# A change to a kernel

A Trainium2 kernel in raw Bass. Each change is traced through the code before it is run; then its result is given, and at the end why.

## The inputs

From the reference program:

~~~python
kernel_name = 'mk_adaln_ffn_d2_seqx_r8_e472f6'
~~~

The reference program's inputs, by name, type and shape:

~~~text
x: float32 [32, 128, 128]
cond_1024: float32 [32, 128]
L0_cond_gate_w: float32 [384, 4]
L0_cond_gate_b: float32 [4]
L0_cond_time_w: float32 [128, 8]
L0_cond_time_b: float32 [8]
L0_cond_ew1: float32 [4, 128, 512]
L0_cond_eb1: float32 [4, 512]
L0_cond_ew2: float32 [4, 512, 128]
L0_cond_eb2: float32 [4, 128]
L0_cond_sw1: float32 [128, 512]
L0_cond_sb1: float32 [512]
L0_cond_sw2: float32 [512, 128]
L0_cond_sb2: float32 [128]
L0_ffn_w_router: float32 [128, 8]
L0_ffn_w_gating: float32 [128, 8]
L0_ffn_w_gate: float32 [8, 128, 512]
L0_ffn_w_up: float32 [8, 128, 512]
L0_ffn_w_down: float32 [8, 512, 128]
L1_cond_W_router: float32 [8, 256]
L1_cond_router_bias: float32 [8]
L1_cond_s_w1: float32 [2, 256, 128]
L1_cond_s_w3: float32 [2, 256, 128]
L1_cond_s_w2: float32 [2, 128, 256]
L1_cond_r_w1: float32 [8, 128, 128]
L1_cond_r_w2: float32 [8, 128, 128]
L1_ffn_U1: float32 [128, 32]
L1_ffn_V1: float32 [32, 512]
L1_ffn_b1: float32 [512]
L1_ffn_U2: float32 [512, 32]
L1_ffn_V2: float32 [32, 128]
L1_ffn_b2: float32 [128]
~~~

## The kernel

This version passes the check below. Parts that the changes do not touch are left out, as marked.

~~~python
from contextlib import ExitStack
import concourse.bass as bass
from concourse import mybir
ALU = mybir.AluOpType
ACT = mybir.ActivationFunctionType
F32 = mybir.dt.float32
F32R = mybir.dt.float32r
AX = mybir.AxisListType.X
P = 128
NB = 32
NT = NB * P
BLK = 512
NBLK = NT // BLK
SEG = (0, 42, 86, 128)
LATE = NBLK - 3
LAG = 5
NH = LAG + 1
NS = 4
NG = 3
NZ = 4
NO = 2
WARM = 2
SM = {}
# ... lines 24 to 30 left out
SMALL = _at
SOON = SM["m2"][1]
AW = 1024
BW = 1536
UP = 2048
DN = 1536
FW = 1184
BIG = 3e38
FULL, HALVES = 13, 8
NGRP = FULL + HALVES
NPAIR = 4 * FULL + 2 * HALVES
def group_order():
    full = [(4 * i, 4, i) for i in range(FULL)]
    half = [(4 * FULL + 2 * i, 2, FULL + i) for i in range(HALVES)]
    return [(full if c == "F" else half).pop(0) for c in "HFFFHFHFFHFHFFHFFHFFH"]
GROUPS = group_order()
FRONT = 6
UROW = 1024 + 4
DROW = 1024 + 1 + P
NR = 3
LOW = slice(64, 96)
class Item:
    def __init__(self, kind, blk, ex, f, last):
        self.kind, self.blk, self.ex, self.f, self.last = kind, blk, ex, f, last
        self.cols = GROUPS[blk][1] * P if kind == "G" else BLK
        self.whole = kind == "F" and blk >= LATE and f % 2 == 1
        self.inplace = kind in "AG"
class Order:
    def __init__(self, sem):
        self.sem, self.at = sem, {}
    def add(self, key):
        self.at[key] = len(self.at) + 1
    def of(self, key):
        return self.sem, self.at[key]
# ... lines 65 to 75 left out
    def shared(blk):
        return [Item("S", blk, f // 2, f % 2, False) for f in range(4)]
    def routed(blk):
        return [Item("R", blk, e, 0, e == 7) for e in range(8)]
    def final(blk):
        return [Item("F", blk, 0, f, f == 3) for f in range(4)]
# ... lines 82 to 90 left out
def bc(ap, axis, shape):
    return ap.unsqueeze(axis).to_broadcast(shape)
def build(nc, x_d, small_d, pack_d, wa_d, wb_d, wc_d, wf_d, scr_d, wup_d, wdown_d, out_d):
    with ExitStack() as ctx:
        def sb(name, shape, dt=F32, c=None):
            return (c or ctx).enter_context(nc.sbuf_tensor(name, shape, dt))
        def sem(name):
            return ctx.enter_context(nc.semaphore(name))
        XT = sb("XT", [P, NBLK, BLK])
        XHL = sb("XHL", [P, NBLK, 2, BLK], F32R)
        XH, XL = XHL[:, :, 0, :], XHL[:, :, 1, :]
        XSAMPLE = XT[:, :, :].rearrange("p b n -> p (b n)").rearrange("p (s t) -> p s t", t=P)
# ... lines 103 to 105 left out
        ST = sb("ST", [P, 2, BW])
        CWB = sb("CWB", [P, 2, 4 * BLK])
        HH = sb("HH", [P, NH, BLK], F32R)
        HL = sb("HL", [P, NH, BLK], F32R)
        TMP = sb("TMP", [P, 2, BLK])
        CB = sb("CB", [P, 2, BLK])
        LR = sb("LR", [P, NB, 16])
        TP = sb("TP", [P, NB, 8])
        Gs = sb("Gs", [P, 3, NB])
        Wseg = sb("Wseg", [P, 3, 4])
        WR = sb("WR", [P, 2, 8], F32R)
        RZ = sb("RZ", [P, 2, 224], F32R)
        small4 = sb("small4", [P, 16, 4])
        pairs = sb("pairs", [P, 2, 4, NPAIR])
        WP = sb("WP", [P, NPAIR])
# ... lines 121 to 131 left out
        GX = sb("GX", [P, NR, BLK], F32, actx)
        GHL = sb("GHL", [P, 2, 2, BLK], F32R, actx)
        AC = sb("AC", [P, NB + 4, P], F32, actx)
        WAS = sb("WAS", [P, 2, 2, 512], F32R, actx)
        GWU = sb("GWU", [P, NR, UROW], F32R, actx)
        GWD = sb("GWD", [P, NR, DROW], F32R, actx)
        WM = sb("WM", [P, 2, BLK], F32, actx)
        actx.close()
        Hf = sb("Hf", [P, NS, BLK])
        FOLD = sb("FOLD", [P, 12, 32])
        WBH1 = sb("WBH1", [P, BW], F32R)
        WBL1 = sb("WBL1", [P, BW], F32R)
        WCH = sb("WCH", [P, UP], F32R)
        WCL = sb("WCL", [P, UP], F32R)
        V2S = sb("V2S", [P, P], F32R)
        V1S = sb("V1S", [P, BLK], F32R)
        Sg = sb("Sg", [P, NG, BLK])
        WD = sb("WD", [P, 12, 4, 32], F32R)
        U2S = sb("U2S", [P, 4, 4, 32], F32R)
        PH = sb("PH", [P, BLK], F32R)
        PS = sb("PS", [P, 2, BLK], F32R)
        QS = sb("QS", [P, BLK], F32R)
        ps = [ctx.enter_context(nc.psum_tensor(f"ps{i}", [P, BLK], F32)) for i in range(8)]
        WBH, WBL = [WBH0, WBH1], [WBL0, WBL1]
        U2F = Sg[:, NG - 1, :]
        zb, ob, ab = ps[0:NZ], ps[NZ:NZ + NO], ps[NZ + NO:8]
        def S(name):
            return sm[:, SM[name][0]:SM[name][1]]
        def col(name, i=0):
            a = SM[name][0] + i
            return sm[:, a:a + 1]
# ... lines 163 to 174 left out
        f_u2 = sem("f_u2")
        f_out = [sem(f"f_out{i}") for i in range(NBLK)]
        s_zero = sem("s_zero")
        s_warm = sem("s_warm")
        s_z = sem("s_z")
        s_down = sem("s_down")
        s_small = sem("s_small")
        s_act = sem("s_act")
        s_prod = sem("s_prod")
        s_gated = sem("s_gated")
        s_hi_act, s_hi_dve = sem("s_hi_act"), sem("s_hi_dve")
        s_lo_dve, s_lo_pool = sem("s_lo_dve"), sem("s_lo_pool")
        s_wa_hi, s_wa_lo, s_wa0_lo = sem("s_wa_hi"), sem("s_wa_lo"), sem("s_wa0_lo")
        s_w_hi, s_w_lo, s_u2 = sem("s_w_hi"), sem("s_w_lo"), sem("s_u2")
        s_fold, s_wd = sem("s_fold"), sem("s_wd")
        s_x_hi, s_x_lo0, s_x_lo, s_x_end = sem("s_x_hi"), sem("s_x_lo0"), sem("s_x_lo"), sem("s_x_end")
        s_a_hi, s_a_lo = sem("s_a_hi"), sem("s_a_lo")
        s_g_hi, s_g_lo = sem("s_g_hi"), sem("s_g_lo")
        s_b_hi, s_b_lo = sem("s_b_hi"), sem("s_b_lo")
        s_fin, s_acc = sem("s_fin"), sem("s_acc")
        s_ab, s_ph, s_ps = sem("s_ab"), sem("s_ph"), sem("s_ps")
        s_chain, s_gp, s_ein, s_exp, s_q4, s_tanh = [sem(n) for n in ("s_chain", "s_gp", "s_ein", "s_exp", "s_q4",
                                                                      "s_tanh")]
        s_max = sem("s_max")
        s_gw, s_wr = sem("s_gw"), sem("s_wr")
        s_rz, s_four = sem("s_rz"), sem("s_four")
        s_seg, s_sel, s_pairs, s_index, s_wm = [sem(n) for n in ("s_seg", "s_sel", "s_pairs", "s_index", "s_wm")]
        items = plan()
        slots = len(items) + LAG + 20
        for k, it in enumerate(items):
            if it:
                it.k = k
        real = [it for it in items if it]
        for n, it in enumerate(real):
            it.n = n
        pos = {(it.kind, it.blk, it.ex, it.f): it for it in real}
        downs = {}
        for it in real:
            near = {1: 1, 2: 1, 3: 2}.get(it.f, 0) if it.kind == "G" and it.blk == NGRP - 1 else 0
            it.d = it.k + LAG - near
            downs.setdefault(it.d, []).append(it)
        def done(kind, blk, ex, f):
            return pos[kind, blk, ex, f].d
        t_g = done("G", NGRP - 1, 0, 3)
        t_a = [max(t_g, done("A", b, 0, 3)) for b in range(NBLK)]
        t_b = [done("B", b, 7, 3) for b in range(NBLK)]
        t_c = [done("R", b, 7, 0) for b in range(NBLK)]
        t_f = [done("F", b, 0, 3) for b in range(NBLK)]
        def when(times, after=0):
            return {t + after: b for b, t in enumerate(times)}
        split_a = {t_g + t: b for b, t in enumerate((4, 5, 6, 7, 9, 12, 13, 14))}
        route_a = {t_g + 5: (0,), t_g + 6: (1, 2), t_g + 7: (3,)}
        logit_a = {t + 1: v[-1] // 4 for t, v in route_a.items() if v[-1] % 4 == 3}
        lag_b = [t + (4 if b % 4 == 3 else 5) for b, t in enumerate(t_b)]
        split_b, route_b, logit_b = when(t_b, 2), when(lag_b[:4]), when(lag_b[:4], 1)
        four = {t_g + 16: "A", lag_b[7]: "B"}
        four_copy = {t + 1: v for t, v in four.items()}
        four_turn, four_logit = [{t + i + (v == "B"): v for t, v in four.items()} for i in (2, 3)]
        build_rz = {pos["G", 10, 0, 3].k: "A", pos["B", 0, 2, 0].k + 7: "B"}
        soft_a = {t_g + 8: 0, t_g + 20: 1}
        soft_at = {}
        for t, g in soft_a.items():
            for step, slot in ((0, 0), (2, 2), (3, 2), (4, 3), (5, 3)) if g == 0 else ((0, 0), (2, 2), (3, 3), (4, 4), (5, 5)):
                soft_at.setdefault(t + slot, []).append((g, step))
        exp_a = {t + 1: g for t, g in soft_a.items()}
        pick = [[lag_b[3] + 1 + i for i in (0, 1, 2, 3, 4, 5, 6, 7, 9, 10)],
                [pos["S", 2, 0, 0].k + i for i in (0, 1, 2, 3, 4, 5, 6, 7, 9, 10)]]
        pick_at = {}
        for g in range(2):
            for i, t in enumerate(pick[g]):
                pick_at[t] = g, i
        soft_b = {pick[g][0]: g for g in range(2)}
        turn_step = [6, 7]
        turn_a = {t + turn_step[g]: g for t, g in soft_a.items()}
        turned_a = {t + turn_step[g] + 1: g for t, g in soft_a.items()}
        turn_b, turned_b = {pick[g][8]: g for g in range(2)}, {pick[g][9]: g for g in range(2)}
        low_rank = when(t_c, 1)
        read_q, last_mm, add_y = when(t_f, 1), when(t_f, 5), when(t_f, 6)
        split_wa = {1 + 2 * j: (1 + j // 2, j % 2) for j in range(8)}
        spilled = {}
        for t, (i, h) in split_wa.items():
# ... lines 256 to 316 left out
        def hidden(it):
            if it.kind in "AGF":
                return s_act, it.n + 1
            return (s_gated, n_gated[it.n]) if it.kind == "R" else (s_prod, n_prod[it.n])
        def hidden_place(it):
            return zb[it.z[0] % NZ][:, 0:it.cols] if it.inplace else Hf[:, it.n % NS, :]
        def z_free(z):
            it, j = z_users[z]
            if it.kind == "R":
                return s_gated, n_gated[it.n]
            if it.inplace:
                return lo[it.n]
            return (s_act, it.n + 1) if j == 0 else (s_prod, n_prod[it.n])
        def sg_free(it):
            n = it.n - NG
            while n >= 0:
                if real[n].kind in "BS":
                    return hidden(real[n])
                n -= NG
            return None
# ... lines 337 to 345 left out
        def o_free(u):
            return (s_fin, u + 1) if u < n_units_ab else (s_ps, u - n_units_ab + 1)
# ... lines 348 to 351 left out
        def acc_done(t):
            return s_acc, sum(GROUPS[g][1] for g in range(min(t + 1, NGRP))) + max(0, t + 1 - NGRP)
        def acc_a(b):
            return acc_done(NGRP - 1) if b < FRONT else (s_fin, pos["A", b, 0, 3].u + 1)
        ab_of, ab_done = {}, Order(s_ab)
        small = Order(s_small)
        ph = Order(s_ph)
        w_hi, w_lo = Order(s_w_hi), Order(s_w_lo)
        scr_slots = {}
        for k in range(slots):
# ... lines 362 to 386 left out
            for layer, route, logit, turn, turned in (("A", route_a, logit_a, turn_a, turned_a),
# ... lines 388 to 399 left out
                if k in logit:
                    ab_done.add((layer, 4 * logit[k] + 3 if layer == "A" else logit[k]))
                if k in turned:
                    ab_done.add((layer, "turn", turned[k]))
                    scr_slots[layer, turned[k]] = k
            if k in four:
                ab_of[four[k], "four", 1] = len(ab_of)
                small.add((four[k], "four"))
            if k in four_turn:
                ab_of[four_turn[k], "logits", 1] = len(ab_of)
                small.add((four_turn[k], "logits"))
            if k in four_logit:
                ab_done.add((four_logit[k], 7))
            if k in low_rank:
                ph.add(("P", low_rank[k]))
            if k in read_q:
                ph.add(("Q", read_q[k]))
                ab_done.add(("Q", read_q[k]))
            if k in last_mm:
                ab_of["y", last_mm[k]] = len(ab_of)
                small.add(("y", last_mm[k]))
            if k in add_y:
                ab_done.add(("y", add_y[k]))
            if LAG <= k < len(items) + LAG and items[k - LAG] and items[k - LAG].kind == "F":
                if items[k - LAG].new and items[k - LAG].blk < NBLK - 1:
                    ab_of["Q", items[k - LAG].blk] = len(ab_of)
            if k in split_wb:
                w_hi.add(("B",) + split_wb[k])
                w_lo.add(("B",) + split_wb[k])
            if k in split_wc:
                w_hi.add(("C",) + split_wc[k])
                w_lo.add(("C",) + split_wc[k])
            if k == split_v1:
                w_hi.add("v1")
            if k == split_v2:
                w_hi.add("v2")
        ab_user = {i: key for key, i in ab_of.items()}
        def ab_bank(key):
            return ab[ab_of[key] % 2]
        def ab_free(key):
            user = ab_user[ab_of[key] - 2]
            if user == "gl":
                user = "t"
            if user[0] == "pick":
                user = "B", "turn", user[1]
            if user[1:2] == ("four",):
                return s_four, 1 if user[0] == "A" else 2
            if user[1:2] == ("logits",):
                user = user[0], 7
            if user[:2] == ("A", "half"):
                user = "A", 4 * user[2] + 3
            return ab_done.of(user)
        def out_place(b):
            return CB[:, b % 2, :] if b < NBLK - 2 else Sg[:, b % 2, :]
        def q_bank(b):
            if b == NBLK - 1:
                return ob[(pos["R", b, 7, 0].u + 1) % NO]
            return ab_bank(("Q", b))
        def pick_place(g):
            v = lambda a: a.rearrange("p (t e) -> p t e", e=8)
            return [v(ab_bank(("pick", g))[:, i * 128:i * 128 + 128]) for i in range(3)]
        def ph_free(key):
            before = [k for k, v in ph.at.items() if v == ph.at[key] - 1]
            if not before:
                return None
            return (s_ps, before[0][1] + 1) if before[0][0] == "P" else ab_done.of(before[0])
# ... lines 466 to 474 left out
        def st_split(key):
            if key[0] == "B":
                return w_lo.of(("B", key[1], 2))
            return [w_lo.of(("C", 0, 512)), w_lo.of(("C", 1, 512)), small.of("fold"), w_hi.of("v2")][key[1]]
# ... lines 479 to 489 left out
        def gate_place(b, ex):
            if b % 2:
                return ST[:, ex // 3, ex % 3 * BLK:ex % 3 * BLK + BLK] if ex < 6 else TMP[:, ex - 6, :]
            return CWB[:, ex // 4, (ex % 4) * BLK:(ex % 4) * BLK + BLK]
        stage_a = [ST[:, 0, 0:AW], ST[:, 1, 0:AW], CWB[:, 0, 0:AW], CWB[:, 0, AW:2 * AW], CWB[:, 1, 0:AW]]
        def tokens(it, part):
            return GHL[:, it.blk % 2, part, 0:it.cols] if it.kind == "G" else XHL[:, it.blk, part, :]
        def tokens_loaded(g):
            return f_gx[g % NR], 16 * sum(GROUPS[i][1] for i in range(g % NR, g + 1, NR))
        def up_weights(it, j):
            if it.kind in "AG":
                a = it.f * P
                wh, wl = expert_weights(0 if it.kind == "A" else it.blk % NR + 1, 0)
                return wh[:, a:a + P], wl[:, a:a + P]
            if it.kind == "B":
                a = j * 512 + it.f * P
                return WBH[it.ex % 2][:, a:a + P], WBL[it.ex % 2][:, a:a + P]
            a = it.ex * 512 + j * 256 + it.f * P if it.kind == "S" else 1024 + it.ex * P
            return WCH[:, a:a + P], WCL[:, a:a + P]
        def down_weights(it):
            if it.kind in "AG":
                a = it.f * P
                wh, wl = expert_weights(0 if it.kind == "A" else it.blk % NR + 1, 1)
                return wh[:, a:a + P], wl[:, a:a + P]
            a = 1024 + it.f * P
            return WBH[it.ex % 2][:, a:a + P], WBL[it.ex % 2][:, a:a + P]
        def expert_weights(i, h):
            if i == 0:
                return WAS[:, h, 0, :], WAS[:, h, 1, :]
            w = (GWD if h else GWU)[:, (i - 1) % NR, :]
            return w[:, 0:512], w[:, 512:1024]
        def biases(g):
            return GWU[:, g % NR, 1024:UROW].bitcast(F32)
        def result_bias(g):
            return GWD[:, g % NR, 1024:1025].bitcast(F32)
        def result_mask(g):
            return GWD[:, g % NR, 1025:DROW].bitcast(F32)
        def block_sums(b):
            return AC[:, 4 * b:4 * b + 4, :].rearrange("p s t -> p (s t)")
        def low_weights(it):
            i = 2 * it.ex + it.f if it.kind == "S" else 4 + it.ex
            return (WD[:, i, :, :] if it.kind in "SR" else U2S[:, it.f, :, :]).rearrange("p r c -> p (r c)")
        def sync_program(e):
            e.dma_start(XT[:, 0, :], x_d[:, 0:BLK]).then_inc(f_x[0], 16)
            e.dma_start(stage_a[0][:, 512:AW], wa_d[:, 512:AW]).then_inc(f_wa[1], 16)
            e.dma_start(sm[:, 0:SOON], small_d[:, 0:SOON]).then_inc(f_sm, 16)
            for b in range(1, NBLK):
                e.dma_start(XT[:, b, :], x_d[:, b * BLK:(b + 1) * BLK]).then_inc(f_x[b], 16)
            e.dma_start(stage_a[1], wa_d[:, AW:2 * AW]).then_inc(f_st[1], 16)
            for i in range(2, 5):
# ... lines 540 to 543 left out
            for k in range(slots):
# ... lines 545 to 557 left out
                if k in turned_a:
                    g = turned_a[k]
                    e.wait_ge(*ab_done.of(("A", "turn", g)))
                    e.dma_start(scr_d[0, g], q3[:, 0:P]).then_inc(f_scr[0][g], 16)
                    e.wait_ge(f_scr[0][g], 16)
# ... lines 563 to 609 left out
                if k in fill_b:
                    ex = fill_b[k]
                    slot = ex % 2
                    if ex > 1:
                        i = st_fills[slot].index(("B", ex))
                        e.wait_ge(*st_split(st_fills[slot][i - 1]))
                        if st_fills[slot][i - 1] == ("C", 3):
                            e.wait_ge(*small.of("fold"))
# ... lines 618 to 620 left out
                    else:
                        e.wait_ge(s_wa_lo, 1)
                        e.wait_ge(s_wa0_lo, 1)
                    e.dma_start(ST[:, slot, :], wb_d[ex]).then_inc(f_st[slot], 16)
                if k in turned_b:
                    g = turned_b[k]
                    e.wait_ge(*ab_done.of(("B", "turn", g)))
                    e.dma_start(scr_d[1, g], q3[:, 0:P]).then_inc(f_scr[1][g], 16)
                if k in fill_c:
                    i = fill_c[k]
                    slot = i % 2
                    j = st_fills[slot].index(("C", i))
                    e.wait_ge(*st_split(st_fills[slot][j - 1]))
                    if i < 2:
                        e.dma_start(ST[:, slot, 0:1024], wc_d[:, i * 1024:i * 1024 + 1024]).then_inc(f_st[slot], 16)
                    elif i == 2:
                        e.dma_start(ST[:, slot, 0:DN], wc_d[:, UP:UP + DN]).then_inc(f_st[slot], 16)
                    else:
                        e.dma_start(ST[:, slot, 0:FW], wf_d).then_inc(f_st[slot], 16)
                if k == whole_u2:
                    e.wait_ge(*hidden(pos["S", NBLK - 1, 1, 1]))
                    e.dma_start(U2F, wf_d[:, 544:1056]).then_inc(f_u2, 16)
                if k in add_y:
                    b = add_y[k]
                    e.wait_ge(*ab_done.of(("y", b)))
                    e.dma_start(out_d[:, b * BLK:b * BLK + BLK], out_place(b)).then_inc(f_out[b], 16)
                if LAG <= k < len(items) + LAG and items[k - LAG]:
                    it = items[k - LAG]
                    if it.kind == "B" and it.last and it.blk % 4 == 3 and it.ex < 7:
                        g = it.blk // 4
                        e.wait_ge(s_fin, it.u + 1)
                        src = scr_d[0, g].rearrange("(e t) k -> e (t k)", e=8)[it.ex + 1].partition_broadcast(P)
                        e.dma_start(CWB[:, g, :], src).then_inc(f_cw[g], 16)
            for b in range(NBLK):
                e.wait_ge(f_out[b], 16)
        def indices(engine, g, a, b, most):
            _, v = nc.values_load_multi_w_load_instructions(
                index[0:1, GROUPS[g][2], a:b], engines=(engine,), min_val=0, max_val=most,
                skip_runtime_bounds_check_because="the table counts 32 samples and 4 experts and is clamped")
            return v
        def sources(g):
            return indices(mybir.EngineType.SP, g, 0, GROUPS[g][1], NB - 1) + indices(mybir.EngineType.SP, g, 4, 5, 3)
        def load_tokens(e, g, v):
            for j in range(GROUPS[g][1]):
                e.dma_start(GX[:, g % NR, j * P:j * P + P],
                            XSAMPLE[:, bass.ds(v[j], 1), :].rearrange("p s t -> p (s t)")).then_inc(f_gx[g % NR], 16)
        def load_up(e, g, v):
            e.dma_start(GWU[:, g % NR, :].bitcast(F32),
                        wup_d[bass.ds(v[-1], 1)].rearrange("x p n -> (x p) n")).then_inc(f_gu[g % NR], 16)
        def load_down(e, g, v):
            e.dma_start(GWD[:, g % NR, :].bitcast(F32),
                        wdown_d[bass.ds(v[-1], 1)].rearrange("x p n -> (x p) n")).then_inc(f_gd[g % NR], 16)
        def tensor_program(e):
            e.wait_ge(s_zero, 1)
            for i in range(WARM):
                n = BLK - 64 * i
                mm = e.matmul(ps[NZ - 1][:, 0:n], AC[:, 4 * FRONT, :], block_sums(FRONT)[:, 0:n], start=True, stop=True)
            mm.then_inc(s_warm, 1)
            for k in range(slots):
                if k == g_in:
                    bk = ab_bank("gl")
                    e.wait_ge(s_gp, 1)
                    e.matmul(bk[0:NB, 4:12], sc[:, :], S("tw"), start=True, stop=True)
# ... lines 684 to 686 left out
                    for n, (i, j) in enumerate(terms):
                        mm = e.matmul(bk[0:NB, 0:4], Gs[:, i, :], Wseg[:, j, :], start=n == 0, stop=n == len(terms) - 1)
                    mm.then_inc(s_small, 1)
                if k == g_sort:
                    bk = ab_bank("t")
# ... lines 692 to 694 left out
                    e.matmul(bk[0:NB, 260:264], S("ones")[0:NB, 0:NB], small4[0:NB, 3, :], start=True,
                             stop=True).then_inc(s_small, 1)
                if k == g_table:
                    bk = ab_bank("t")
                    e.wait_ge(s_pairs, 1)
                    for x in range(4):
                        mm = e.matmul(bk[:, 264:264 + NPAIR], S("sample")[0:NB, :], pairs[0:NB, 0, x, :], start=x == 0,
                                      stop=x == 3)
                    mm.then_inc(s_small, 1)
                if k == g_gates:
                    bk = ab_bank("t")
# ... lines 706 to 708 left out
                    for x in range(4):
                        mm = e.matmul(bk[:, 264 + NPAIR:264 + 2 * NPAIR], S("ones")[0:NB, :], pairs[0:NB, 1, x, :],
                                      start=x == 0, stop=x == 3)
                    mm.then_inc(s_small, 1)
                if k == text + 2:
                    e.wait_ge(*ab_free("text"))
                    e.wait_ge(s_gp, 2)
                    e.matmul(ab_bank("text")[:, 0:256], S("ones"), q0[:, 0:256], start=True, stop=True).then_inc(
                        s_small, 1)
                if k in route_a:
                    for b in route_a[k]:
# ... lines 720 to 723 left out
                        for t in range(4):
                            c = (4 * (b % 4) + t) * 16
                            mm = e.matmul(bk[:, c:c + 16], AC[:, 4 * b + t, :], S("rw"), start=True, stop=True)
                        mm.then_inc(s_small, 1)
                if k in turn_a:
                    g = turn_a[k]
                    e.wait_ge(*ab_free(("A", "turn", g)))
                    e.wait_ge(s_q4, 1 + g)
                    e.transpose(ab_bank(("A", "turn", g))[:, 0:P], q4[:, :], S("ident")).then_inc(s_small, 1)
                if k in route_b:
                    b = route_b[k]
# ... lines 735 to 738 left out
                    for t in range(4):
# ... lines 740 to 742 left out
                        mm = e.matmul(bk[:, c], XL[:, b, t * P:t * P + P], wr, start=False, stop=True)
                    mm.then_inc(s_small, 1)
                if k in four:
                    layer = four[k]
# ... lines 747 to 751 left out
                    for q in range(4):
                        w = RZ[:, 0 if layer == "A" else 1, 96 - 32 * q:224 - 32 * q]
                        e.matmul(bk[:, :], w, XH[:, 4 + q, :], start=q == 0, stop=False)
                        mm = e.matmul(bk[:, :], w, XL[:, 4 + q, :], start=False, stop=q == 3)
                    mm.then_inc(s_small, 1)
                if k in four_turn:
                    layer = four_turn[k]
                    bk = ab_bank((layer, "logits", 1))
                    e.wait_ge(*ab_free((layer, "logits", 1)))
                    e.wait_ge(s_four, 1 if layer == "A" else 2)
                    for t in range(4):
                        mm = e.transpose(bk[:, t * P:t * P + P], CB[:, 0, t * P:t * P + P], S("ident"))
                    mm.then_inc(s_small, 1)
                if k in turn_b:
                    g = turn_b[k]
                    e.wait_ge(*ab_free(("B", "turn", g)))
                    e.wait_ge(s_q4, 3 + g)
                    e.transpose(ab_bank(("B", "turn", g))[:, 0:P], q4[:, :], S("ident")).then_inc(s_small, 1)
                if k == fold:
                    bk = ab_bank("fold")
                    e.wait_ge(*ab_free("fold"))
                    e.wait_ge(f_st[0], 16 * st_count["C", 2])
                    e.wait_ge(f_st[1], 16 * st_count["C", 3])
                    for i in range(12):
                        mm = e.matmul(bk[:, i * 32:i * 32 + 32], ST[:, 0, i * P:i * P + P], ST[:, 1, 0:32],
                                      start=True, stop=True)
                    mm.then_inc(s_small, 1)
                if k in last_mm:
                    b = last_mm[k]
                    bk = ab_bank(("y", b))
                    e.wait_ge(*ab_free(("y", b)))
                    e.wait_ge(*ab_done.of(("Q", b)))
                    e.matmul(bk[:, :], V2S[:, :], QS[:, :], start=True, stop=True).then_inc(s_small, 1)
                if k < len(items) and items[k]:
                    up(e, items[k])
                for it in downs.get(k, ()):
                    down(e, it)
        def up(e, it):
            for j, z in enumerate(it.z):
                if z >= NZ:
                    e.wait_ge(*z_free(z - NZ))
                elif z == NZ - 1:
                    e.wait_ge(s_warm, 1)
                if it.kind == "F":
                    if it.f == 0:
                        e.wait_ge(s_ps, it.blk + 1)
                    e.matmul(zb[z % NZ][:, :], V1S[:, it.f * P:it.f * P + P], PS[:, it.blk % 2, :], start=True,
                             stop=True).then_inc(s_z, 1)
                    continue
                o = zb[z % NZ][:, 0:it.cols]
                wh, wl = up_weights(it, j)
# ... lines 803 to 839 left out
                if fresh and it.kind == "S":
                    e.wait_ge(s_b_lo, it.blk + 1)
                e.matmul(o, wh, tokens(it, 1), start=False, stop=True).then_inc(s_z, 1)
        def down(e, it):
            hs, n = it.n % NH, it.cols
            if it.kind in "SRF":
# ... lines 846 to 862 left out
                e.wait_ge(*lo[it.n])
                e.matmul(bk[:, :], w, HL[:, hs, :], start=False, stop=it.last).then_inc(s_down, 1)
                return
            bk = ob[it.u % NO]
# ... lines 867 to 882 left out
            e.wait_ge(*lo[it.n])
            e.matmul(bk[:, 0:n], wh, HL[:, hs, 0:n], start=False, stop=it.last).then_inc(s_down, 1)
        def scalar_program(e):
            e.dma_start(stage_a[0][:, 0:P], wa_d[:, 0:P]).then_inc(f_tile, 16)
# ... lines 887 to 889 left out
            e.wait_ge(f_tile, 16)
            e.activation(WAS[:, 0, 0, 0:P], stage_a[0][:, 0:P], ACT.Copy).then_inc(s_tile_hi, 1)
            e.wait_ge(f_wa[0], 16)
            e.activation(WAS[:, 0, 0, P:512], stage_a[0][:, P:512], ACT.Copy).then_inc(s_wa_hi, 1)
            e.wait_ge(f_wa[1], 16)
            e.activation(WAS[:, 1, 0, :], stage_a[0][:, 512:AW], ACT.Copy).then_inc(s_wa_hi, 1)
            e.wait_ge(f_sm, 16)
            e.activation(sc[:, :], S("cond"), ACT.Tanh, scale=0.5).then_inc(s_tanh, 1)
            e.activation(Wseg[:, 0, :], S("gw")[:, 0:4], ACT.Copy, scale=1.0 / 128).then_inc(s_gw, 1)
            e.activation(Wseg[:, 1:3, :].rearrange("p k e -> p (k e)"), S("gw")[:, 4:12], ACT.Copy,
                         scale=1.0 / 86).then_inc(s_gw, 1)
            for k in range(slots):
# ... lines 902 to 904 left out
                if k == split_x4:
                    e.wait_ge(f_x[4], 16)
                    e.wait_ge(s_x_hi, 4)
                    e.activation(XH[:, 4, :], XT[:, 4, :], ACT.Copy).then_inc(s_x_hi, 1)
                if k in split_a:
                    b = split_a[k]
                    e.wait_ge(*acc_a(b))
                    e.wait_ge(s_z, pos["A", b, 0, 3].z[0] + 1)
                    e.activation(XH[:, b, :], block_sums(b), ACT.Copy).then_inc(s_a_hi, 1)
                if k in exp_a:
                    g = exp_a[k]
# ... lines 916 to 922 left out
                if k in split_b:
                    b = split_b[k]
                    e.wait_ge(*acc_done(t_of["B", b, 7]))
                    e.wait_ge(s_z, pos["B", b, 7, 3].z[1] + 1)
                    e.activation(XH[:, b, :], XT[:, b, :], ACT.Copy).then_inc(s_b_hi, 1)
                if k in four_copy:
                    layer = four_copy[k]
                    e.wait_ge(*small.of((layer, "four")))
                    e.activation(CB[:, 0, :], ab_bank((layer, "four", 1))[:, :], ACT.Copy).then_inc(s_four, 1)
                if k in soft_b:
                    g = soft_b[k]
                    e.wait_ge(*ab_done.of(("B", 4 * g + 3)))
                    e.activation(pick_place(g)[0], LR[:, 16 * g:16 * g + 16, 0:8], ACT.Sigmoid).then_inc(s_exp, 1)
                if k in low_rank:
                    b = low_rank[k]
                    e.wait_ge(s_down, pos["R", b, 7, 0].n + 1)
                    if ph_free(("P", b)):
                        e.wait_ge(*ph_free(("P", b)))
                    e.activation(PH[:, :], ob[pos["R", b, 7, 0].u % NO][:, :], ACT.Copy).then_inc(s_ph, 1)
                if k in read_q:
                    b = read_q[k]
                    e.wait_ge(s_down, pos["F", b, 0, 3].n + 1)
                    e.wait_ge(*ph_free(("Q", b)))
                    e.activation(PH[:, :], q_bank(b)[:, :], ACT.Copy).then_inc(s_ph, 1)
                if k in split_g:
                    g = split_g[k]
                    c = slice(0, GROUPS[g][1] * P)
                    e.wait_ge(*tokens_loaded(g))
                    if g >= 2:
                        e.wait_ge(s_z, pos["G", g - 2, 0, 3].z[0] + 1)
                    e.activation(GHL[:, g % 2, 0, c], GX[:, g % NR, c], ACT.Copy).then_inc(s_g_hi, 1)
                if k < len(items) and items[k]:
                    it = items[k]
                    z = it.z[0]
                    e.wait_ge(s_z, z + 1)
                    if it.kind in "AGF":
                        if not it.inplace:
                            e.wait_ge(*lo[it.n - NS])
                        if it.kind == "F":
                            bias = col("b1", it.f)
                        elif it.kind == "A":
                            bias = col("sb1", it.f)
                        else:
                            bias = biases(it.blk)[:, it.f:it.f + 1]
                            e.wait_ge(f_gu[it.blk % NR], 16 * (it.blk // NR + 1))
                        e.activation(hidden_place(it), zb[z % NZ][:, 0:it.cols], ACT.Gelu_apprx_tanh,
                                     bias=bias).then_inc(s_act, 1)
                    elif it.kind == "R":
                        e.activation(zb[z % NZ][:, :], zb[z % NZ][:, :], ACT.Gelu).then_inc(s_act, 1)
# ... lines 972 to 975 left out
                if 1 <= k <= len(items) and items[k - 1] and items[k - 1].hi_act:
                    it = items[k - 1]
                    e.wait_ge(*hidden(it))
                    if it.n >= NH:
                        e.wait_ge(s_down, it.n - NH + 1)
                    e.activation(HH[:, it.n % NH, 0:it.cols], hidden_place(it), ACT.Copy).then_inc(s_hi_act, 1)
                for it in read.get(k, ()):
                    if it.kind == "A" and it.blk < FRONT:
                        e.wait_ge(s_down, it.n + 1)
                        e.activation(block_sums(it.blk), ob[it.u % NO][:, :], ACT.Identity,
                                     bias=col("sb2")).then_inc(s_fin, 1)
        def vector_program(e):
            n_chain = [0]
            def link(i):
                n_chain[0] += 1
                i.then_inc(s_chain, 1)
            def after():
                e.wait_ge(s_chain, n_chain[0])
            def gates(k):
# ... lines 995 to 1030 left out
                if k == text + 4:
                    e.wait_ge(*small.of("text"))
                    e.tensor_copy(TP[:, :, :], ab_bank("text")[:, 0:256].rearrange("p (b e) -> p b e", e=8)).then_inc(
                        s_ab, 1)
                if k == g_best:
# ... lines 1036 to 1074 left out
                    def before(out, number):
                        wide = bc(bc(number, 1, [NB, 5, 4]), 3, shape)
                        link(e.tensor_tensor(more, wide, upto, ALU.is_gt))
                        after()
                        link(e.tensor_reduce(out, more.rearrange("p a e j -> p a (e j)"), AX, ALU.add))
                        after()
# ... lines 1081 to 1111 left out
                    e.tensor_tensor(pairs[0:NB, 0, :, :], bc(S("slot")[0:NB, :], 1, shape), bc(key, 2, shape),
                                    ALU.is_equal).then_inc(s_pairs, 1)
# ... lines 1114 to 1166 left out
                if k == g_weight:
                    e.wait_ge(*small.of("gates"))
                    e.tensor_copy(WP[:, :], bj[:, 264 + NPAIR:264 + 2 * NPAIR]).then_inc(s_ab, 1)
                if k in split_end:
                    b, part = split_end[k]
                    if part == 0:
                        e.wait_ge(f_x[b], 16)
                        e.tensor_copy(XH[:, b, :], XT[:, b, :]).then_inc(s_x_end, 1)
                    else:
                        e.wait_ge(s_x_end, 2 * b - 11)
                        e.tensor_tensor(XL[:, b, :], XT[:, b, :], XH[:, b, :].bitcast(F32), ALU.subtract).then_inc(
                            s_x_end, 1)
            def soft(g, k):
# ... lines 1180 to 1186 left out
                if k == 0:
                    e.wait_ge(*ab_done.of(("A", 4 * g + 3)))
                    after()
                    e.tensor_reduce(ra, v, AX, ALU.max).then_inc(s_max, 1)
# ... lines 1191 to 1213 left out
                if k == 10:
                    e.wait_ge(*small.of(("A", "turn", g)))
                    e.tensor_copy(q3[:, 0:P], ab_bank(("A", "turn", g))[:, 0:P]).then_inc(s_ab, 1)
            def choose(g, k):
                s3 = [P, 16, 8]
# ... lines 1219 to 1277 left out
                if k == 9:
                    e.wait_ge(*small.of(("B", "turn", g)))
                    e.tensor_copy(q3[:, 0:P], ab_bank(("B", "turn", g))[:, 0:P]).then_inc(s_ab, 1)
            def finish(it):
                bk = ob[it.u % NO]
# ... lines 1283 to 1307 left out
            e.wait_ge(f_x[0], 16)
            e.tensor_copy(XH[:, 0, :], XT[:, 0, :]).then_inc(s_x_hi, 1)
            e.wait_ge(s_tile_hi, 1)
            e.tensor_tensor(WAS[:, 0, 1, 0:P], stage_a[0][:, 0:P], WAS[:, 0, 0, 0:P].bitcast(F32),
                            ALU.subtract).then_inc(s_tile_lo, 1)
            e.wait_ge(s_x_hi, 1)
            e.tensor_tensor(XL[:, 0, :], XT[:, 0, :], XH[:, 0, :].bitcast(F32), ALU.subtract).then_inc(s_x_lo0, 1)
            e.wait_ge(s_wa_hi, 1)
            e.tensor_tensor(WAS[:, 0, 1, P:512], stage_a[0][:, P:512], WAS[:, 0, 0, P:512].bitcast(F32),
                            ALU.subtract).then_inc(s_wa0_lo, 1)
            e.wait_ge(f_x[1], 16)
            e.tensor_copy(XH[:, 1, :], XT[:, 1, :]).then_inc(s_x_hi, 1)
            for k in range(slots):
                gates(k)
                if k == split_x4:
                    e.wait_ge(s_x_hi, 5)
                    e.wait_ge(s_x_lo, 3)
                    e.tensor_tensor(XL[:, 4, :], XT[:, 4, :], XH[:, 4, :].bitcast(F32), ALU.subtract).then_inc(s_x_lo, 1)
                if k in split_a:
                    b = split_a[k]
# ... lines 1328 to 1330 left out
                if k in logit_a:
                    g = logit_a[k]
                    e.wait_ge(*small.of(("A", 4 * g + 3)))
                    e.tensor_copy(LR[:, 16 * g:16 * g + 16, :], ab_bank(("A", "half", g))[:, 0:256].rearrange(
                        "p (t e) -> p t e", e=16)).then_inc(s_ab, 1)
                if k in build_rz:
                    layer = build_rz[k]
# ... lines 1338 to 1343 left out
                if k in four_logit:
# ... lines 1345 to 1354 left out
                    after()
                    e.tensor_tensor(out, got[:, :, :, 0:n], out, ALU.add).then_inc(s_ab, 1)
                for g, step in soft_at.get(k, []):
                    soft(g, step)
                if k in turned_a:
                    soft(turned_a[k], 10)
                if k in logit_b:
# ... lines 1362 to 1366 left out
                    e.tensor_tensor(LR[:, 4 * b:4 * b + 4, 0:8], got[:, :, 0, :], LR[:, 4 * b:4 * b + 4, 0:8],
                                    ALU.add).then_inc(s_ab, 1)
                if k in pick_at:
                    choose(*pick_at[k])
                if k in split_b:
                    b = split_b[k]
                    e.wait_ge(s_b_hi, b + 1)
                    e.tensor_tensor(XL[:, b, :], XT[:, b, :], XH[:, b, :].bitcast(F32), ALU.subtract).then_inc(
                        s_b_lo, 1)
                if k in split_wb:
# ... lines 1377 to 1397 left out
                if k == folded:
                    bk = ab_bank("fold")
                    e.wait_ge(*small.of("fold"))
                    e.tensor_scalar(FOLD[:, 0:4, :], bk[:, 0:128].rearrange("p (i c) -> p i c", c=32), 0.125, None,
                                    ALU.mult).then_inc(s_fold, 1)
                    e.tensor_scalar(FOLD[:, 4:12, :], bk[:, 128:384].rearrange("p (i c) -> p i c", c=32), 0.25, None,
                                    ALU.mult).then_inc(s_ab, 1)
                if k == split_v2:
                    link(e.tensor_copy(V2S[:, :], ST[:, 1, 1056:1184]))
                    after()
                    e.tensor_tensor(V2S[LOW, :], ST[LOW, 1, 1056:1184], V2S[LOW, :].bitcast(F32),
                                    ALU.subtract).then_inc(s_w_hi, 1)
                if k in low_rank:
                    b = low_rank[k]
                    e.wait_ge(*ph.of(("P", b)))
                    if b >= 2:
                        e.wait_ge(s_z, pos["F", b - 2, 0, 3].z[0] + 1)
                    e.scalar_tensor_tensor(out=PS[:, b % 2, :], in0=PH[:, :].bitcast(F32), scalar=col("m2"),
                                           in1=ob[pos["R", b, 7, 0].u % NO][:, :], op0=ALU.mult,
                                           op1=ALU.add).then_inc(s_ps, 1)
                if k in read_q:
                    b = read_q[k]
                    e.wait_ge(*ph.of(("Q", b)))
                    if b:
                        e.wait_ge(*small.of(("y", b - 1)))
                    e.scalar_tensor_tensor(out=QS[:, :], in0=PH[:, :].bitcast(F32), scalar=col("m2"),
                                           in1=q_bank(b)[:, :], op0=ALU.mult, op1=ALU.add).then_inc(s_ab, 1)
                if k in add_y:
                    b = add_y[k]
                    e.wait_ge(*small.of(("y", b)))
                    if 2 <= b < NBLK - 2:
                        e.wait_ge(f_out[b - 2], 16)
                    e.scalar_tensor_tensor(out=out_place(b), in0=ab_bank(("y", b))[:, :], scalar=col("b2"),
                                           in1=XT[:, b, :], op0=ALU.add, op1=ALU.add).then_inc(s_ab, 1)
                if k < len(items) and items[k] and items[k].kind in "BS":
                    it = items[k]
                    z = it.z[1]
                    e.wait_ge(s_act, it.n + 1)
                    e.wait_ge(s_z, z + 1)
                    e.wait_ge(*lo[it.n - NS])
                    e.tensor_tensor(Hf[:, it.n % NS, :], zb[z % NZ][:, :], Sg[:, it.n % NG, :], ALU.mult).then_inc(
                        s_prod, 1)
                if k < len(items) and items[k] and items[k].kind == "R":
                    it = items[k]
                    e.wait_ge(s_act, it.n + 1)
                    e.wait_ge(f_gate[it.blk % 2][it.ex], 16 * (it.blk // 2 + 1))
# ... lines 1444 to 1446 left out
                if 1 <= k <= len(items) and items[k - 1] and not items[k - 1].whole:
                    it = items[k - 1]
                    c = slice(0, it.cols)
                    h, f, l = HH[:, it.n % NH, c], hidden_place(it), HL[:, it.n % NH, c]
                    if not it.hi_act:
# ... lines 1452 to 1461 left out
        def gpsimd_program(e):
# ... lines 1463 to 1468 left out
            e.wait_ge(s_x_hi, 2)
            e.tensor_tensor(XL[:, 1, :], XT[:, 1, :], XH[:, 1, :].bitcast(F32), ALU.subtract).then_inc(s_x_lo, 1)
            for k in range(slots):
                if k in split_wa:
# ... lines 1473 to 1481 left out
                for b in split_x.get(k, ()):
                    e.wait_ge(f_x[b], 16)
                    if b == 5:
                        e.wait_ge(s_x_hi, 5)
                        e.wait_ge(s_x_lo, 4)
                    e.tensor_copy(XH[:, b, :], XT[:, b, :]).then_inc(s_x_hi, 1)
                    e.wait_ge(s_x_hi, b + 1)
                    e.tensor_tensor(XL[:, b, :], XT[:, b, :], XH[:, b, :].bitcast(F32), ALU.subtract).then_inc(s_x_lo, 1)
                if k in split_wb:
                    ex, j = split_wb[k]
# ... lines 1492 to 1512 left out
                if k == folded + 1:
                    e.wait_ge(s_fold, 1)
                    e.wait_ge(*ab_done.of("fold"))
                    for r in range(3):
                        e.tensor_copy(WD[:, :, r, :], FOLD[:, :, :]).then_inc(s_wd, 1)
# ... lines 1518 to 1520 left out
                if LAG <= k < len(items) + LAG and items[k - LAG] and items[k - LAG].kind == "G" and items[k - LAG].f == 1:
# ... lines 1522 to 1524 left out
                    if g == 0:
                        e.wait_ge(*ab_done.of("t"))
                    if g >= 2:
                        e.wait_ge(s_fin, pos["G", g - 2, 0, 3].u + 1)
# ... lines 1529 to 1552 left out
                for it in read.get(k, ()):
# ... lines 1554 to 1561 left out
                    if it.kind == "B":
                        t = t_of["B", it.blk, it.ex]
                        e.wait_ge(s_fin, it.u + 1)
                        e.wait_ge(*acc_done(t - 1))
                        e.tensor_tensor(XT[:, it.blk, :], XT[:, it.blk, :], TMP[:, t % 2, :], ALU.add).then_inc(
                            s_acc, 1)
        block = ctx.enter_context(nc.Block())
        @block.sync
        def _(e):
            sync_program(e)
        @block.tensor
        def _(e):
            tensor_program(e)
        @block.scalar
        def _(e):
            scalar_program(e)
        @block.vector
        def _(e):
            vector_program(e)
        @block.gpsimd
        def _(e):
            gpsimd_program(e)
def kernel(**inputs):
# ... lines 1585 to 1590 left out
    def rows(w):
        return w.reshape(-1, P, w.shape[-1]).transpose(1, 0, 2).reshape(P, -1)
    def cols(v):
        return v.reshape(-1, P).T
    def every(v):
        return np.broadcast_to(v.reshape(1, -1), (P, v.size))
# ... lines 1597 to 1599 left out
    small = {
        "gw": rows(a["L0_cond_gate_w"]), "tw": a["L0_cond_time_w"], "wrx": wr[:, :P].T, "wrt": wr[:, P:].T,
        "rw": np.concatenate([a["L0_ffn_w_router"], a["L0_ffn_w_gating"]], 1),
        "gb": every(a["L0_cond_gate_b"]), "tb": every(a["L0_cond_time_b"]), "rb": every(a["L1_cond_router_bias"]),
        "sb1": cols(a["L0_cond_sb1"]),
        "sb2": cols(a["L0_cond_sb2"]), "b1": cols(a["L1_ffn_b1"]), "b2": cols(a["L1_ffn_b2"]),
# ... lines 1606 to 1613 left out
    small = np.concatenate([small[n] for n in SM], 1)
# ... lines 1615 to 1629 left out
    u2 = rows(np.tile(a["L1_ffn_U2"], (1, 4)))
    wf = [a["L1_ffn_U1"], np.tile(a["L1_ffn_V1"], (4, 1)), u2, np.tile(a["L1_ffn_V2"], (4, 1))]
    nc = bacc.Bacc("TRN2", target_bir_lowering=False, num_devices=1)
    arrays, args = {}, []
    for name, v in [("x", x), ("small", small), ("pack", pack), ("wa", np.concatenate(wa, 1)), ("wb", wb),
# ... lines 1635 to 1637 left out
        args.append(nc.dram_tensor(f"in_{name}_dram", v.shape, mybir.dt.from_np(v.dtype), kind="ExternalInput").ap())
    args.append(nc.dram_tensor("scratch", (2, 2, P, P), F32, kind="Internal").ap())
    args.append(nc.dram_tensor("expert_up", (4, P, UROW), F32, kind="Internal").ap())
    args.append(nc.dram_tensor("expert_down", (4, P, DROW), F32, kind="Internal").ap())
    args.append(nc.dram_tensor("out_0_dram", (P, NT), F32, kind="ExternalOutput").ap())
# ... lines 1643 to 1648 left out
~~~

## The check

Each version is built for the chip and then run in the instruction-level simulator with its race detector on. The run must end, and the outputs must be finite and agree with the reference within bounds. A version can fail by a data race, a semaphore race, a deadlock, NaN or inf, wrong values, a read of memory that it has not written, or a refusal by the build. The simulator fills memory that was never written with NaN and refuses most reads of bytes that still belong to an earlier tile.

## Change 1, to the kernel above

~~~diff
--- before.py
+++ after.py
@@ -196,6 +196,7 @@
         s_chain, s_gp, s_ein, s_exp, s_q4, s_tanh = [sem(n) for n in ("s_chain", "s_gp", "s_ein", "s_exp", "s_q4",
                                                                       "s_tanh")]
         s_max = sem("s_max")
+        s_end = sem("s_end")
         s_gw, s_wr = sem("s_gw"), sem("s_wr")
         s_rz, s_four = sem("s_rz"), sem("s_four")
         s_seg, s_sel, s_pairs, s_index, s_wm = [sem(n) for n in ("s_seg", "s_sel", "s_pairs", "s_index", "s_wm")]
@@ -415,10 +416,15 @@
             if k in read_q:
                 ph.add(("Q", read_q[k]))
                 ab_done.add(("Q", read_q[k]))
+                if read_q[k] == NBLK - 1:
+                    ph.add(("Q", NBLK))
+                    ab_done.add(("Q", NBLK))
             if k in last_mm:
                 ab_of["y", last_mm[k]] = len(ab_of)
                 small.add(("y", last_mm[k]))
-            if k in add_y:
+                if last_mm[k] == NBLK - 1:
+                    small.add(("y", NBLK))
+            if k in add_y and add_y[k] < NBLK - 1:
                 ab_done.add(("y", add_y[k]))
             if LAG <= k < len(items) + LAG and items[k - LAG] and items[k - LAG].kind == "F":
                 if items[k - LAG].new and items[k - LAG].blk < NBLK - 1:
@@ -640,10 +646,17 @@
                 if k == whole_u2:
                     e.wait_ge(*hidden(pos["S", NBLK - 1, 1, 1]))
                     e.dma_start(U2F, wf_d[:, 544:1056]).then_inc(f_u2, 16)
-                if k in add_y:
+                if k in add_y and add_y[k] < NBLK - 2:
                     b = add_y[k]
                     e.wait_ge(*ab_done.of(("y", b)))
                     e.dma_start(out_d[:, b * BLK:b * BLK + BLK], out_place(b)).then_inc(f_out[b], 16)
+                if k in add_y and add_y[k] == NBLK - 1:
+                    for h in range(2):
+                        a = h * (BLK // 2)
+                        c = (NBLK - 1) * BLK + a
+                        e.wait_ge(s_end, h + 1)
+                        e.dma_start(out_d[:, c:c + BLK // 2], out_place(NBLK - 1)[:, a:a + BLK // 2]).then_inc(
+                            f_out[NBLK - 1], 16)
                 if LAG <= k < len(items) + LAG and items[k - LAG]:
                     it = items[k - LAG]
                     if it.kind == "B" and it.last and it.blk % 4 == 3 and it.ex < 7:
@@ -652,7 +665,7 @@
                         src = scr_d[0, g].rearrange("(e t) k -> e (t k)", e=8)[it.ex + 1].partition_broadcast(P)
                         e.dma_start(CWB[:, g, :], src).then_inc(f_cw[g], 16)
             for b in range(NBLK):
-                e.wait_ge(f_out[b], 16)
+                e.wait_ge(f_out[b], 16 if b < NBLK - 1 else 32)
         def indices(engine, g, a, b, most):
             _, v = nc.values_load_multi_w_load_instructions(
                 index[0:1, GROUPS[g][2], a:b], engines=(engine,), min_val=0, max_val=most,
@@ -780,6 +793,13 @@
                     b = last_mm[k]
                     bk = ab_bank(("y", b))
                     e.wait_ge(*ab_free(("y", b)))
+                    if b == NBLK - 1:
+                        e.matmul(bk[:, :], S("ident"), XT[:, b, :], start=True, stop=False)
+                        for h in range(2):
+                            c = slice(h * (BLK // 2), h * (BLK // 2) + BLK // 2)
+                            e.wait_ge(*ab_done.of(("Q", b + h)))
+                            e.matmul(bk[:, c], V2S[:, :], QS[:, c], start=False, stop=True).then_inc(s_small, 1)
+                        continue
                     e.wait_ge(*ab_done.of(("Q", b)))
                     e.matmul(bk[:, :], V2S[:, :], QS[:, :], start=True, stop=True).then_inc(s_small, 1)
                 if k < len(items) and items[k]:
@@ -943,7 +963,21 @@
                     b = read_q[k]
                     e.wait_ge(s_down, pos["F", b, 0, 3].n + 1)
                     e.wait_ge(*ph_free(("Q", b)))
-                    e.activation(PH[:, :], q_bank(b)[:, :], ACT.Copy).then_inc(s_ph, 1)
+                    if b == NBLK - 1:
+                        for h in range(2):
+                            c = slice(h * (BLK // 2), h * (BLK // 2) + BLK // 2)
+                            e.activation(PH[:, c], q_bank(b)[:, c], ACT.Copy).then_inc(s_ph, 1)
+                    else:
+                        e.activation(PH[:, :], q_bank(b)[:, :], ACT.Copy).then_inc(s_ph, 1)
+                if k in add_y and add_y[k] == NBLK - 1:
+                    b = NBLK - 1
+                    for h in range(2):
+                        c = slice(h * (BLK // 2), h * (BLK // 2) + BLK // 2)
+                        e.wait_ge(*small.of(("y", b + h)))
+                        e.activation(out_place(b)[:, c], ab_bank(("y", b))[:, c], ACT.Identity,
+                                     bias=col("b2")).then_inc(s_end, 1)
+                    e.wait_ge(*ab_done.of(("y", b - 1)))
+                    e.dma_start(out_d[:, (b - 1) * BLK:b * BLK], out_place(b - 1)).then_inc(f_out[b - 1], 16)
                 if k in split_g:
                     g = split_g[k]
                     c = slice(0, GROUPS[g][1] * P)
@@ -1420,9 +1454,16 @@
                     e.wait_ge(*ph.of(("Q", b)))
                     if b:
                         e.wait_ge(*small.of(("y", b - 1)))
-                    e.scalar_tensor_tensor(out=QS[:, :], in0=PH[:, :].bitcast(F32), scalar=col("m2"),
-                                           in1=q_bank(b)[:, :], op0=ALU.mult, op1=ALU.add).then_inc(s_ab, 1)
-                if k in add_y:
+                    if b == NBLK - 1:
+                        for h in range(2):
+                            c = slice(h * (BLK // 2), h * (BLK // 2) + BLK // 2)
+                            e.wait_ge(*ph.of(("Q", b + h)))
+                            e.scalar_tensor_tensor(out=QS[:, c], in0=PH[:, c].bitcast(F32), scalar=col("m2"),
+                                                   in1=q_bank(b)[:, c], op0=ALU.mult, op1=ALU.add).then_inc(s_ab, 1)
+                    else:
+                        e.scalar_tensor_tensor(out=QS[:, :], in0=PH[:, :].bitcast(F32), scalar=col("m2"),
+                                               in1=q_bank(b)[:, :], op0=ALU.mult, op1=ALU.add).then_inc(s_ab, 1)
+                if k in add_y and add_y[k] < NBLK - 1:
                     b = add_y[k]
                     e.wait_ge(*small.of(("y", b)))
                     if 2 <= b < NBLK - 2:
~~~

### Trace

**Step 1. The hunks in order.**
1. Semaphore `s_end` is new.
2. In the order tables, `ph` and `ab_done` gain `("Q", 8)`, `small` gains `("y", 8)`, and `ab_done` loses `("y", 7)`.
3. Sync: the output DMA of blocks 0 to 5 stays. Block 7 goes in two halves on `s_end`, and block 6 leaves this queue.
4. The final wait for `f_out[7]` becomes 32.
5. Tensor: for b=7, an identity matmul of `XT[:, 7, :]` fills the y bank, then two 256-column V2S matmuls accumulate, followed by `continue`.
6. Scalar: `PH` is copied in halves from `q_bank(7)`. The y bank is read in halves into `out_place(7)`, and the block 6 DMA is added.
7. Vector: `QS` is written in halves. `add_y` for b=7 goes.

**Step 2. Do the counts still agree?**
`ph`: Scalar increments `s_ph` once per half, so `("Q",7)` and `("Q",8)` are met in that order. Vector waits for `ph.of(("Q", b + h))` and increments `s_ab` twice, matching the two `ab_done.add` calls. Within a slot the table puts read_q before add_y, and Vector's code does the same, so `("y",6)` falls in its place whichever slot comes first. `small`: the identity matmul has no increment and the two halves have one each, against two `small.add` calls. The counts agree.

**Step 3. Does anything still ask for `ab_done.of(("y", 7))`?**
Sync's `add_y[k] < NBLK - 2` and Vector's `< NBLK - 1` exclude it. Scalar asks for `("y", b - 1)`, which is block 6 and still added. `ab_free` looks back two users, and no printed bank user is added after `("y",7)`. No missing key appears.

**Step 4. Does `continue` drop work?**
`last_mm[7]` is `t_f[7] + 5`, where `t_f[7] = k + LAG` of the item F 7,3. If that item closes the plan (`plan` is partly left out), no `up` or `down` belongs to that slot: items end 10 slots earlier and downs 5 earlier. `slots = len(items) + LAG + 20` covers +6 for the Scalar reads. Nothing printed is lost.

**Step 5. Is `XT[:, 7, :]` final when the tensor engine reads it?**
Gpsimd's last add increments `s_acc`; Scalar waits `acc_done(t_of["B", b, 7])` before the `XH` copy and `s_b_hi`. Vector waits `s_b_hi` and increments `s_b_lo`. Tensor waits `s_b_lo, it.blk + 1` for S items. That chain puts the identity matmul after every printed write of XT block 7. `S("ident")` was already read by Tensor in the transposes.

**Step 6. Accumulation and operands.**
The identity matmul is fp32 on both operands with 512 columns, which is exactly one bank. `start=True` clears the bank's bits and the matmul then sets all 512 columns; the two `start=False` matmuls add over 0:256 and 256:512. Matmuls run in program order on this engine, so the seed precedes both. The result is x + V2ᵀQ, and Scalar's Identity adds `col("b2")`. This equals the old `scalar_tensor_tensor` result up to rounding.

**Step 7. `out_place(7)` and the DMAs.**
`out_place(7)` is `Sg[:, 1, :]`. Scalar writes it after `small.of(("y",7))`, which follows Tensor's wait for Q, which follows Vector's earlier products in order; old readers are done. Sync waits `s_end` 1 for columns 0:256 and 2 for 256:512, so each DMA reads only finished columns. The two DMAs share `f_out[7]`, but the only wait is for the full 32. Block 6 goes from Scalar's queue after `ab_done.of(("y", 6))`, and sync waits 16 at the end. No wait cycle: Scalar's wait needs Tensor, which needs Vector, which needs Scalar's earlier PH copies.

**Step 8. The Q bank, read by two engines.**
Scalar issues `PH[:, 0:256]` and then `PH[:, 256:512]` from `q_bank(7)`, one `ob` bank, with no wait between. After the first increment Vector may start `in1=q_bank(b)[:, 0:256]`. Could Scalar's second read be running? Nothing orders it: Vector waits only `ph.of(("Q",7))` there, and the wait for `("y",6)` concerns Tensor. The old code had one read and one increment, which kept the engines apart. The Trainium skill's PSUM page says that two different engines on one bank and quadrant at once collide, reads against reads and disjoint columns included. Whether the detector counts two reads is not certain, but the order is missing.

**Step 9. The y bank, written by Tensor while Scalar reads it.**
Let the semaphore value for `("y",7)` be n. Tensor's half 0 completes and makes `s_small` n. Scalar's `e.wait_ge(*small.of(("y", b + h)))` with h=0 passes, and it reads `ab_bank(("y", 7))[:, 0:256]` on all 128 partitions. Tensor meanwhile needs only `ab_done.of(("Q", 8))` before writing `bk[:, 256:512]` of the same bank. Is there a wait on `s_end` in Tensor, or on n+1 in Scalar before its first read? Neither: Scalar waits n+1 only before its second read, and Tensor never waits for Scalar's first.

Timing makes the overlap likely. Vector's second QS half follows the first directly, so Q 8 arrives about one 256-column Vector operation after Q 7; Tensor's first half and Scalar's read occupy that same stretch and go on past it. Scalar's read may thus be under way when the second matmul writes. The columns are disjoint, but the same skill page makes the unit bank × 32-partition quadrant, and a matmul write with a ScalarE read is a listed collision.

**Step 10. Is the split of QS itself sound?**
Vector writes `QS[:, 256:512]` while Tensor reads `QS[:, 0:256]`: disjoint SBUF bytes, with no bank rule. The earlier wait on `small.of(("y", 6))` frees the whole QS. This closes.

**Step 11. Weighing.**
Counts, seed, output place and DMAs hold. What remains is two unordered pairs in one PSUM bank: Scalar with Vector on the Q bank (reads only), and Tensor's second half against Scalar's first read on the y bank. The second is the stronger, a write against a read with no wait on any path. The doubt is whether the detector judges by bank or by bytes; by bytes, the version would pass. The forecast is a PSUM bank conflict, reported as a data race.

Verdict before the run: it fails with a data race (chance of passing: 42 in 100).

### Result

The version failed with a data race.

~~~text
PsumBankConflict: PSUM bank conflict (core 0): DVE READ(ps5) and the earlier Activation READ(ps5) both use PSUM bank 5, partitions 0-31, and nothing orders them: the earlier instruction is Activation instruction #1014 and engine DVE is only synchronized with Activation instructions through #1013.
Prior Instruction I-10210 : ACT Activation out=[dt.float32r@PH_set+256:[[512, 128], [1, 256]]] in=[dt.float32@ps5_set+256:[[512, 128], [1, 256]], 0, 1, 0] func=ActivationFunctionType.Copy  update:S[s_ph]++1
Current Instruction I-13352 : DVE TensorScalarPtr wait:S[s_ph]>=16 out=[dt.float32r@QS_set:[[512, 128], [1, 256]]] in=[dt.float32@PH_set:[[512, 128], [1, 256]], dt.float32@sm_set+135:[[780, 128], [1, 1]], dt.float32@ps5_set:[[512, 128], [1, 256]]] op0=AluOpType.mult reverse0=False op1=AluOpType.add reverse1=False apply_transpose=False is_tensor_scalar_addr=False is_scalar_tensor_tensor=True is_tensor_tensor_scan=False negate_second_output=False  update:S[s_ab]++1
~~~

## Trying a fix

Step 8 found this: Activation #1014 copies `PH+256` from `ps5`, while DVE, released by `s_ph>=16` and synchronized only through #1013, reads `ps5`. Vector must await both copies. Step 9's y-bank pair needs the same cure: Scalar must await both Tensor halves before either read.

~~~diff
--- before.py
+++ after.py
@@ -974,5 +974,5 @@
                     for h in range(2):
                         c = slice(h * (BLK // 2), h * (BLK // 2) + BLK // 2)
-                        e.wait_ge(*small.of(("y", b + h)))
+                        e.wait_ge(*small.of(("y", NBLK)))
                         e.activation(out_place(b)[:, c], ab_bank(("y", b))[:, c], ACT.Identity,
                                      bias=col("b2")).then_inc(s_end, 1)
@@ -1458,5 +1458,5 @@
                         for h in range(2):
                             c = slice(h * (BLK // 2), h * (BLK // 2) + BLK // 2)
-                            e.wait_ge(*ph.of(("Q", b + h)))
+                            e.wait_ge(*ph.of(("Q", NBLK)))
                             e.scalar_tensor_tensor(out=QS[:, c], in0=PH[:, c].bitcast(F32), scalar=col("m2"),
                                                    in1=q_bank(b)[:, c], op0=ALU.mult, op1=ALU.add).then_inc(s_ab, 1)
~~~

`("Q", NBLK)` is Scalar's last `s_ph` increment, so both copies end before Vector touches the Q bank. `("y", NBLK)` is Tensor's last `s_small` increment, so its writes end before Scalar's first y-bank read. Neither awaited instruction needs the waiter, so no cycle arises, and no count changes. The remaining risk is a hidden refusal of the accumulation group, seeded over 512 columns and closed in two halves; it seems small. Chance of passing: 87 in 100.

The patched version stopped with an error in the simulator.

~~~text
RuntimeError: I-7304: start=False matmul into ps7 outside an open accumulation group in that PSUM bank (none started, already stopped, or the data belongs to another group): missing start=True?
~~~

### A second try, on top of the first

The bank conflict no longer shows, and the simulator now stops at a fault in the accumulation group that the first one hid. `I-7304` is a `start=False` matmul into `ps7`, likely the y bank of block 7; the message does not say which half. The change opens one group with the 512-column identity matmul, `stop=False`. Its V2S loop then gives `stop=True` at h=0 as well as at h=1. So the first half closes the group, and the second half, still `start=False`, finds none open. Each half needs a group that opens and stops on its own columns. Seeding each half directly before its V2S matmul supplies that, and also serves if the half's columns had to match the seed's. The printed `g_in` code likewise closes one group before opening another in the same bank.

~~~diff
--- before.py
+++ after.py
@@ -795,7 +795,7 @@
                     e.wait_ge(*ab_free(("y", b)))
                     if b == NBLK - 1:
-                        e.matmul(bk[:, :], S("ident"), XT[:, b, :], start=True, stop=False)
                         for h in range(2):
                             c = slice(h * (BLK // 2), h * (BLK // 2) + BLK // 2)
+                            e.matmul(bk[:, c], S("ident"), XT[:, b, c], start=True, stop=False)
                             e.wait_ge(*ab_done.of(("Q", b + h)))
                             e.matmul(bk[:, c], V2S[:, :], QS[:, c], start=False, stop=True).then_inc(s_small, 1)
~~~

Each 256-column group now starts with its identity matmul and ends with its V2S matmul. The second start clears the bank's bits, but the first half's data stays and needs no further addition. Scalar still reads only after both halves, and `s_small` keeps its two increments. The remaining risk is a refusal of fp32 and float32r matmuls in one group, or a later fault in the output halves; neither has printed evidence. Chance of passing: 86 in 100.

The patched version passed the check.

The run confirms that the patched version builds, ends and gives right values; it was not run on a chip. The waits cure the bank conflict. They give up two overlaps: Vector's first `QS` half with Scalar's second `PH` copy, and Scalar's first y-bank read with Tensor's second half. The halves and the seed through Tensor stay. The second try's sentence that each half needs a group that opens and stops on its own columns is stricter than the message shows: it asks only for a group still open in the bank, and `stop=True` on the second half alone, under the one shared start, might also have served; that was not run. This second edit meets the simulator's rule for groups and mends no harm that the chip would be expected to do. The wait on `("y", NBLK)` was never tested alone, so step 9's fault is not proven by a run.

## Why change 1 failed

The rule that decides the first fault is the one that step 8 takes from the Trainium skill's PSUM page: two engines on one bank and 32-partition quadrant need an order, even for two reads of disjoint columns. Before the change, one Scalar read with one increment stood before Vector's read of the Q bank.

The second fault falls under the simulator's rule for groups: for matmuls issued as they are here, `start=False` needs an accumulation group still open in its bank, and `stop=True` closes it. The old y matmul opened and closed its own group.

On a chip the first fault can do harm: the page measured a ScalarE read with a VectorE read raising `PSUM_COLLISION` when the streams overlap, mostly with wrong data. Whether this version overlaps there was not run. The early `stop=True` alone should do none, since the same page found that `last_mm` has no observable effect and the bits stay set.

The trace in hindsight. The forecast of a data race from a PSUM bank conflict was right. Step 8 decides it: it names the exact pair of reads and the missing order. Step 11 called the other pair "the stronger"; the message names step 8's pair. The result settles two doubts: the detector counts two reads, and it judges by bank rather than bytes.

Step 6 followed the has-written bits, which is enough for the sum, but did not follow `stop=True`. Both halves set it after one shared start, and the simulator refused that once the bank conflict was gone. So step 11 is wrong that the seed holds, that only two unordered pairs remain, and that by bytes the version would pass: the simulator would still have refused the second half. The forecast of the first try had named this risk.

Step 9's pair, Tensor's second half against Scalar's first read of the y bank, is likely a fault, but no run reported it: the check stopped earlier, and the first try added the missing order before the simulator reached it. The patched version lacks the pair. Step 4 rested on the partly omitted `plan`.

To carry over. When a PSUM read is split into halves with an increment each, check that every access by another engine to that bank and the same 32-partition quadrants is ordered against each half, before it or after it, even where both only read and the columns are disjoint. When a matmul is split, check also that each half has an open group, and that no earlier half has stopped it.
